# A change to a kernel

A Trainium2 kernel in Tile. Each change is traced through the code before it is run; then its result is given, and at the end why.

## The inputs

From the reference program:

~~~python
kernel_name = 'mk_conv_seq_d4_conv_nchw96_9845b7'
~~~

The reference program's inputs, by name, type and shape:

~~~text
x: float32 [64, 96, 28, 28]
L0_conv_r_w1: float32 [24, 96]
L0_conv_r_b1: float32 [24]
L0_conv_r_w2: float32 [4, 24]
L0_conv_r_b2: float32 [4]
L0_conv_exp_w: float32 [576, 96]
L0_conv_bn1_g: float32 [576]
L0_conv_bn1_b: float32 [576]
L0_conv_bn1_m: float32 [576]
L0_conv_bn1_v: float32 [576]
L0_conv_dw_w: float32 [4, 576, 5, 5]
L0_conv_bn2_g: float32 [576]
L0_conv_bn2_b: float32 [576]
L0_conv_bn2_m: float32 [576]
L0_conv_bn2_v: float32 [576]
L0_conv_se_w1: float32 [24, 576]
L0_conv_se_b1: float32 [24]
L0_conv_se_w2: float32 [576, 24]
L0_conv_se_b2: float32 [576]
L0_conv_pw_w: float32 [4, 96, 576]
L0_conv_bn3_g: float32 [96]
L0_conv_bn3_b: float32 [96]
L0_conv_bn3_m: float32 [96]
L0_conv_bn3_v: float32 [96]
L1_conv_w1: float32 [576, 96, 1, 1]
L1_conv_g1: float32 [576]
L1_conv_b1: float32 [576]
L1_conv_m1: float32 [576]
L1_conv_v1: float32 [576]
L1_conv_wd: float32 [576, 1, 3, 3]
L1_conv_g2: float32 [576]
L1_conv_b2: float32 [576]
L1_conv_m2: float32 [576]
L1_conv_v2: float32 [576]
L1_conv_w3: float32 [96, 576, 1, 1]
L1_conv_g3: float32 [96]
L1_conv_b3: float32 [96]
L1_conv_m3: float32 [96]
L1_conv_v3: float32 [96]
L2_conv_ln_g: float32 [96]
L2_conv_ln_b: float32 [96]
L2_conv_p1_w: float32 [96, 96]
L2_conv_p1_b: float32 [96]
L2_conv_p2_in_w: float32 [96, 96]
L2_conv_p2_in_b: float32 [96]
L2_conv_p2_dw_w: float32 [96, 1, 3, 3]
L2_conv_p2_dw_b: float32 [96]
L2_conv_A_log: float32 [96, 16]
L2_conv_Dp: float32 [96]
L2_conv_x_proj_w: float32 [38, 96]
L2_conv_dt_proj_w: float32 [96, 6]
L2_conv_dt_proj_b: float32 [96]
L2_conv_n2_g: float32 [96]
L2_conv_n2_b: float32 [96]
L2_conv_ca_w1: float32 [12, 96]
L2_conv_ca_b1: float32 [12]
L2_conv_ca_w2: float32 [96, 12]
L2_conv_ca_b2: float32 [96]
L3_conv_w1: float32 [576, 96, 1, 1]
L3_conv_g1: float32 [576]
L3_conv_b1: float32 [576]
L3_conv_m1: float32 [576]
L3_conv_v1: float32 [576]
L3_conv_wd: float32 [576, 1, 3, 3]
L3_conv_g2: float32 [576]
L3_conv_b2: float32 [576]
L3_conv_m2: float32 [576]
L3_conv_v2: float32 [576]
L3_conv_w3: float32 [96, 576, 1, 1]
L3_conv_g3: float32 [96]
L3_conv_b3: float32 [96]
L3_conv_m3: float32 [96]
L3_conv_v3: float32 [96]
~~~

## The kernel

This version passes the check below. Parts that the changes do not touch are left out, as marked.

~~~python
from contextlib import ExitStack
import numpy as np
import concourse.bass as bass
import concourse.tile as tile
from concourse import mybir
from concourse._compat import with_exitstack
F32 = mybir.dt.float32
AF = mybir.ActivationFunctionType
ALU = mybir.AluOpType
AX = mybir.AxisListType
PSUM = bass.MemoryType.PSUM
P = 128
C = 96
HID = 576
HW = 784
HALF = 392
NT = 5
E = 4
RH = 24
NS = 16
R = 6
MID = 12
SEQ = 196
LSEQ = 197
J = 3
NQ = 4
# ... lines 27 to 32 stand in the diff
    def add(self, name, a, once=False):
        self.parts[once].append((name, np.asarray(a, dtype=np.float32)))
    def array(self):
        cols, self.at = [], {}
        for once in (False, True):
            n = 0
            for name, a in self.parts[once]:
                self.at[name] = (once, n, a.shape)
                v = np.zeros((P, int(np.prod(a.shape[1:]))), np.float32)
                v[: a.shape[0]] = a.reshape(a.shape[0], -1)
                cols.append(v)
                n += v.shape[1]
            if not once:
                self.keep = n
        return np.concatenate(cols, axis=1)
def _lanes(a):
    out = np.zeros((P, NT) + a.shape[1:], np.float32)
    for t in range(4):
        out[:, t] = a[t * P : (t + 1) * P]
    out[:64, 4] = a[4 * P :]
    out[64:, 4] = a[4 * P :]
    return out
def _rows(v):
    return np.tile(np.asarray(v)[None, :], (P, 1))
def _pack_bn(p, name, ins, g, b, m, v, lanes):
    for k, key in zip("gbmv", (g, b, m, v)):
        a = ins[key]
        p.add(f"{name}{k}", lanes(a) if lanes else a[:, None], once=True)
def _groups(a, cb):
    nb = 64 // cb
    v = np.broadcast_to(a.reshape((NG, nb, 1, cb) + a.shape[1:]), (NG, nb, 2, cb) + a.shape[1:])
    return np.moveaxis(v.reshape((NG, P) + a.shape[1:]), 0, 1)
def _parity(cb):
    lane = np.arange(P) // cb % 2
    return 0.5 * np.stack([lane == 0, lane == 1], axis=1).astype(np.float32)
def _taps(w, cb):
    k = w.shape[1]
    v = w.reshape(HID // cb, cb, k, k)
    out = np.zeros((cb, k + 1, HID // cb, k, 2), np.float32)
    for o in range(2):
        for ky in range(k):
            out[:, ky + o, :, :, o] = v[:, :, ky].transpose(1, 0, 2)
    return _pairs(out.reshape((k + 1) * cb, HID // cb, k, 2), cb)
def _pairs(a, cb):
    rest = a.shape[1:]
    return a.reshape(cb, -1, 2, *rest).swapaxes(0, 1).reshape(-1, *rest)
def pack_l0(ins):
    q = {k[len("L0_conv_") :]: np.asarray(v) for k, v in ins.items() if k.startswith("L0_conv_")}
    p = Pack()
    p.add("r_w1", q["r_w1"].T)
    p.add("r_b1", q["r_b1"][:, None])
    p.add("r_w2", q["r_w2"].T)
    p.add("r_b2", _rows(q["r_b2"]))
    p.add("w1", q["exp_w"].T)
    _pack_bn(p, "bn1", q, "bn1_g", "bn1_b", "bn1_m", "bn1_v", _lanes)
# ... lines 88 to 105 stand in the diff
    return p
def experts(ins):
    w = np.asarray(ins["L0_conv_pw_w"]).transpose(0, 2, 1).reshape(E, NG, 2, 2, 16, C)
    return np.ascontiguousarray(w.transpose(0, 2, 4, 3, 1, 5).reshape(P, 2 * NG * C), dtype=np.float32)
def pack_l1(ins, layer):
    pre = f"L{layer}_conv_"
    q = {k[len(pre) :]: np.asarray(v) for k, v in ins.items() if k.startswith(pre)}
# ... lines 113 to 122 stand in the diff
    q = {k[len("L2_conv_") :]: np.asarray(v) for k, v in ins.items() if k.startswith("L2_conv_")}
    p = Pack()
    for name in ("ln_g", "ln_b", "Dp", "ca_b2"):
        p.add(name, q[name][:, None], once=True)
    for name in ("p1_b", "p2_dw_b", "n2_g", "n2_b", "ca_b1"):
        p.add(name, q[name][:, None])
    p.add("p1", q["p1_w"].T)
    p.add("p2", np.concatenate([q["p2_in_w"].T, q["p2_in_b"][None, :]]))
    dw = np.zeros((4, 32, J, 3, 2, 32), np.float32)
    ch = np.arange(32)
    for o in range(2):
        for ky in range(3):
            dw[ky + o, ch, :, :, o, ch] = q["p2_dw_w"][:, 0, ky].reshape(J, 32, 3).transpose(1, 0, 2)
    p.add("dw", dw.reshape(P, -1))
    alog = q["A_log"].reshape(J, 32, NQ, 4)
    p.add("A", alog.transpose(1, 3, 2, 0).reshape(P, NQ * J), once=True)
    xp = np.zeros((C, 48), np.float32)
    order = np.arange(NS).reshape(2, 2, 4).transpose(0, 2, 1).reshape(NS)
    xp[:, :NS] = q["x_proj_w"][R : R + NS][order].T
    xp[:, 32 : 32 + NS] = q["x_proj_w"][R + NS :][order].T
    p.add("xp", xp)
    p.add("xdt", q["x_proj_w"][:R], once=True)
    wdt = np.zeros((C + 1, C), np.float32)
    wdt[:R] = q["dt_proj_w"].T
    wdt[C] = q["dt_proj_b"]
    p.add("wdt", wdt, once=True)
    p.add("ca1", q["ca_w1"].T)
    p.add("ca2", q["ca_w2"].T)
    p.add("sel", np.repeat(np.eye(32, dtype=np.float32), 4, axis=0))
    p.add("ones", np.full((C, C), 1.0 / C, np.float32))
    return p
PE, ACT, DVE, POOL, SP = "PE", "ACT", "DVE", "POOL", "SP"
EXP, LN, SILU = "exp", "ln", "silu"
ENGINE = {
    mybir.EngineType.PE: PE,
    mybir.EngineType.Activation: ACT,
    mybir.EngineType.DVE: DVE,
    mybir.EngineType.Pool: POOL,
    mybir.EngineType.SP: SP,
}
# ... lines 163 to 169 stand in the diff
        self.pool, self.ap, self.users, self.left, self.end = pool, None, 0, 0, 0.0
    def __call__(self):
        return self.ap
class Op:
    pass
class Plan:
    AHEAD = 45.0
    HOP = {PE: 1.0, DVE: 0.6, ACT: 0.4, POOL: 0.4, SP: 0.2}
# ... lines 178 to 182 left out
    WARM, WINDOW = 0.7, 3.4
    GRACE = {PE: 0.3, ACT: 0.2, DVE: 0.25, POOL: 0.25, SP: 0.0}
# ... lines 185 to 189 left out
    def buf(self, pool):
        return Buf(pool)
    def op(self, engine, cost, fn, r=(), w=(), due=None, table=None, nbytes=0, after=(), land=None, lock=False):
        o = Op()
        o.engine, o.cost, o.fn, o.table, o.nbytes = engine, cost, fn, table, nbytes
        o.land, o.lock = land, lock or engine == POOL
        kind = self.k.kinds.setdefault((fn.__code__, self.tag), len(self.k.kinds))
        o.due = (self.due if due is None else due) + (DUE[kind] if kind < len(DUE) else 0.0)
        o.n = len(self.ops)
        o.bufs = [b for b in (*r, *w) if isinstance(b, Buf)]
        o.allocs = []
        o.target = None
        deps, order = set(), set()
        for key in r:
            if key in self.writer:
                deps.add(self.writer[key])
        for key in w:
            if key in self.writer:
                deps.add(self.writer[key])
            elif isinstance(key, Buf):
                o.allocs.append(key)
                if engine == PE and key.pool == "ps":
                    o.target = key
                if key.pool not in self.ANY_ORDER:
                    order.add(self.latest.get(key.pool, o))
                    self.latest[key.pool] = o
            deps.update(self.readers.get(key, ()))
        for key in after:
            order.update(self.readers.get(key, ()))
            if key in self.writer:
                order.add(self.writer[key])
        for key in r:
            self.readers.setdefault(key, set()).add(o)
        for key in w:
            self.writer[key] = o
            self.readers[key] = set()
        deps.discard(o)
        order -= deps | {o}
        o.out, o.wait, o.ready = [], len(deps) + len(order), 0.0
        for d in deps:
            d.out.append((o, True))
        for d in order:
            d.out.append((o, False))
        for b in set(o.bufs):
            b.left += 1
        self.ops.append(o)
    def run(self, start=0.0):
# ... lines 237 to 239 left out
        table, dma, left, lock, ahead = None, start, len(self.ops), start, None
        used = []
# ... lines 242 to 244 left out
        last = {}
# ... lines 246 to 256 left out
        while left:
# ... lines 258 to 285 left out
            if o.table and o.table != table:
                cost += self.TABLE
                table = o.table
            o.fill = 0.0
            if e == PE:
                lo = t - self.WINDOW
                used = [(max(a, lo), b) for a, b in used if b > lo]
# ... lines 293 to 317 left out
            for d, data in o.out:
                d.wait -= 1
                if data:
                    d.ready = max(d.ready, end + (self.HOP[d.engine] if d.engine != e or o.nbytes else 0.0))
                if not d.wait:
                    queue[d.engine].append(d)
            self.emit(o, last)
        self.span = max(free.values())
        self.free = free
    def emit(self, o, last):
# ... lines 328 to 332 left out
        for i in bb.instructions[n:]:
# ... lines 334 to 337 left out
            if e in last:
                self.k.tc.add_manual_dep(
                    i,
                    last[e].name,
                    mybir.DependencyInfo(mybir.DependencyClass.NoSync, mybir.DependencyReason.DATA),
                    reason="plan",
                )
            if o.behind:
                self.k.tc.add_manual_dep(
                    i,
                    o.behind.last.name,
# ... lines 349 to 352 left out
            last[e] = o.last = i
GRACE_KEYS = (PE, ACT, DVE, POOL, SP)
class Consts:
    def __init__(self, keep, once, at):
        self.tiles, self.at = (keep, once), at
    def __call__(self, name):
        once, off, shape = self.at[name]
        n = int(np.prod(shape[1:]))
        ap = self.tiles[once][: shape[0], off : off + n]
        if len(shape) == 3:
            ap = ap.rearrange("p (a b) -> p a b", a=shape[1])
        elif len(shape) == 4:
            ap = ap.rearrange("p (a b c) -> p a b c", a=shape[1], b=shape[2])
        return ap
class Kernel:
# ... lines 368 to 389 stand in the diff
        du=(1, [P, 512]),
    )
    def __init__(self, ctx, tc, x, out, blobs, packs):
        self.tc, self.nc = tc, tc.nc
        nc = tc.nc
        self.x = x.rearrange("n c h w -> n c (h w)")
        self.out = out.rearrange("n c h w -> n c (h w)")
        pool = lambda name, bufs, **kw: ctx.enter_context(tc.tile_pool(name=name, bufs=bufs, **kw))
# ... lines 398 to 404 stand in the diff
        with self.tc.tile_pool(name="fold", bufs=2) as fold:
            engines = (nc.sync, nc.scalar, nc.sync, nc.scalar)
            self.c = []
            for i, (blob, p) in enumerate(zip(blobs, packs)):
                keep = self.tile([P, p.keep], f"blob{i}")
                once = fold.tile([P, blob.shape[1] - p.keep], F32, name=f"once{i}", bufs=1)
                engines[i].dma_start(keep, blob[:, : p.keep])
                engines[i].dma_start(once, blob[:, p.keep :])
                self.c.append(Consts(keep, once, p.at))
            with self.tc.tile_pool(name="fold_ps", bufs=1, space=PSUM) as banks:
                self.setup(fold, banks)
        self.slots = {name: n for name, (n, _) in self.POOLS.items()}
        work, psum = pool("work", 1), pool("psum", 1, space=PSUM)
        self.pools = {name: psum if name in ("ps", "y", "du") else work for name in self.POOLS}
        self.b = pool("terms", 1, space=PSUM).tile([P, 1024], F32, name="b")
        self.nc.vector.memset(self.b, 0.0)
        self.plan, self.kinds = None, {}
# ... lines 422 to 430 left out
    def tile(self, shape, name):
        return self.cpool.tile(shape, F32, name=name)
# ... lines 433 to 437 left out
    def bn(self, c, name, eps, key):
# ... lines 439 to 441 left out
        scale = self.tile(shape, f"{key}_{name}s")
        bias = self.tile(shape, f"{key}_{name}b")
        self.rsqrt(scale, v, eps, bias)
        nc.vector.tensor_tensor(scale, scale, g, ALU.mult)
        nc.vector.tensor_tensor(bias, m, scale, ALU.mult)
        nc.vector.tensor_tensor(bias, b, bias, ALU.subtract)
        return scale, bias
    def row_of(self, banks, scale, eye, name):
        nc = self.nc
        nc.vector.tensor_scalar(eye[1], eye[0], scale, None, ALU.mult)
        ps = banks.tile([P, 512], F32, name=name)
        nc.tensor.matmul(ps[:, :C], self.ones[:C], eye[1], start=True, stop=True)
        return ps[:, :C]
    def fold_bn3(self, row, w3):
        k = w3.shape[1]
        self.nc.vector.tensor_tensor(w3, w3, row.rearrange("p (a o) -> p a o", a=1).to_broadcast([P, k, C]), ALU.mult)
    def spread_taps(self, out, taps, mask):
        k, n = taps.shape
        cb = mask.shape[1]
        self.nc.gpsimd.tensor_tensor(
            out,
            taps.rearrange("k (n a) -> k n a", a=1).to_broadcast([k, n, cb]),
            mask.rearrange("k (a c) -> k a c", a=1).to_broadcast([k, n, cb]),
            ALU.mult,
        )
    def setup(self, fold, banks):
# ... lines 468 to 472 left out
        self.mhalf = self.tile([P, NG], "mhalf")
        nc.vector.memset(self.mhalf, -0.5)
        self.ones = fold.tile([P, P], F32, name="ones", bufs=1)
        nc.vector.memset(self.ones, 1.0)
        self.bn1_0 = self.bn(c0, "bn1", 1e-3, "l0")
        self.bn2_0 = self.bn(c0, "bn2", 1e-3, "l0")
        s3, self.b3_0 = self.bn(c0, "bn3", 1e-3, "l0")
        eye = c0("eye"), fold.tile([C, C], F32, name="diagonal", bufs=2)
        row = self.row_of(banks, s3, eye, "fold_row0")
        self.w3_0 = self.tile([P, 2, NG, C], "w3_0")
        w3 = self.w3_0.rearrange("p i g o -> p (i g o)")
        nc.sync.dma_start(w3, self.experts)
        self.fold_bn3(row, w3.rearrange("p (k o) -> p k o", o=C))
        self.ir = {}
        for layer, c in ((1, c1), (3, c3)):
            k = f"l{layer}"
            bn1 = self.bn(c, "bn1", 1e-5, k)
            bn2 = self.bn(c, "bn2", 1e-5, k)
            s3, b3 = self.bn(c, "bn3", 1e-5, k)
# ... lines 492 to 503 stand in the diff
        nc.vector.tensor_copy(self.wdelta[:C], ps[:C, :C])
        nc.vector.tensor_copy(self.wdelta[C:], c2("wdt")[C:])
        ps = banks.tile([P, 512], F32, name="fold_ps")
        nc.tensor.matmul(ps[:C, :1], c2("p1"), c2("ln_b"), start=True, stop=True)
        nc.vector.tensor_tensor(c2("p1_b"), c2("p1_b"), ps[:C, :1], ALU.add)
        ps = banks.tile([P, 512], F32, name="fold_ps2")
# ... lines 510 to 526 left out
        self.dd = self.tile([C, 3, 2, SEQ], "dd")
        self.bc = self.tile([48, HALF], "bc")
# ... lines 529 to 531 left out
        self.bcd = [self.dpool.tile([48, HALF], F32, name=f"bcd{i}") for i in range(2)]
        self.ddd = [self.dpool.tile([C, 3 * HALF], F32, name=f"ddd{i}") for i in range(2)]
# ... lines 534 to 540 left out
        self.ex = {(i, k): self.dpool.tile([HID, 2, 16, 32], F32, name=f"ex{i}_{k}") for i in range(3) for k in (3, 5)}
        for t in self.ex.values():
            nc.sync.dma_start(t[4 * P :].rearrange("c o r w -> c (o r w)"), self.pads[0][:64].rearrange("c o r w -> c (o r w)"))
        self.npad = self.ndecay = 0
    def job(self, layer, t, ex):
        if layer == 0:
# ... lines 547 to 556 stand in the diff
        pl.tag = d["layer"]
        w1 = d["c"]("w1")
        scale, bias = d["bn1"]
        def evict(dst, ps, t):
            dst = dst[:, ::-1] if d["k"] == 3 else dst
            nc.scalar.activation(
                dst,
                ps()[:, :HALF].rearrange("p (r o w) -> p o r w", o=2, w=28),
                d["func"],
                bias=bias[:, t : t + 1],
                scale=scale[:, t : t + 1],
            )
        for t in range(4):
# ... lines 570 to 572 left out
            for h in range(2):
                ps = pl.buf("ps")
                def mm(ps=ps, t=t, h=h):
                    nc.tensor.matmul(
                        ps()[:, :HALF], w1[:, t * P : t * P + P], x[:, h * HALF : (h + 1) * HALF], start=True, stop=True
                    )
                pl.op(PE, 0.68, mm, r=d["keys"], w=[ps], after=[("pad", i, h)])
                pl.op(
                    ACT, 0.68, lambda ps=ps, t=t, h=h, pad=pad: evict(pad[:, :, 1 + 7 * h : 8 + 7 * h, 2:30], ps, t),
                    r=[ps], w=[("pad", i, h)], table=d["table"],
                )
            def send(t=t, pad=pad):
                src, dst = (v.rearrange("p o r w -> p o (r w)") for v in (pad, ex[P * t : P * t + P]))
                if d["k"] == 3:
                    src = bass.AP(src.tensor, src.offset, [src.ap[0], [512 + 32, 2], [1, 480]])
                    dst = dst[:, :, :480]
                nc.scalar.dma_start(dst, src)
            pl.op(
                ACT, 0.35, send,
                r=[("pad", i, 0), ("pad", i, 1)], w=[("ex", d["exkey"], t)], nbytes=524288, land=3.5,
            )
            yield
            pl.tag = d["layer"]
        ps, pad = pl.buf("ps"), self.hpad
        def mm():
            for h in range(2):
                nc.tensor.matmul(
                    ps()[64 * h : 64 * h + 64, :HALF],
                    w1[:, 4 * P :],
                    x[:, h * HALF : (h + 1) * HALF],
                    start=True,
                    stop=True,
                )
        def store():
            for h in range(2):
                dst = ex[4 * P :, :, 1 + 7 * h : 8 + 7 * h].rearrange("p o r w -> p o (r w)")
                if d["k"] == 3:
                    dst = bass.AP(dst.tensor, dst.offset, [dst.ap[0], [512 - 32, 2], [1, 224]])
                nc.scalar.dma_start(dst, pad[64 * h : 64 * h + 64].rearrange("p o r w -> p o (r w)"))
        pl.op(PE, 0.68, mm, r=d["keys"], w=[ps], after=["hpad"])
# ... lines 613 to 702 stand in the diff
        if d["layer"] == 0:
# ... lines 704 to 735 stand in the diff
        nc, pl, c = self.nc, self.plan, d["c"]
        rw, hdb, ps, pt, pk = pl.buf("rw"), pl.buf("hdb"), pl.buf("ps"), pl.buf("ps"), pl.buf("ps")
        kern = d["kern"] = pl.buf("kern")
        mix = d["mix"] = pl.buf("mix")
        pl.op(DVE, 0.97, lambda: nc.vector.tensor_reduce(rw()[:C, 9:10], d["x"], AX.X, ALU.add), r=d["keys"], w=[rw])
        pl.op(
            PE, 0.2, lambda: nc.tensor.matmul(ps()[:RH, :1], c("r_w1"), rw()[:C, 9:10], start=True, stop=True),
            r=[rw], w=[ps],
        )
        pl.op(
            ACT, 0.35,
            lambda: nc.scalar.activation(
                hdb(), ps()[:RH, :1].to_broadcast([RH, P]), AF.Relu, bias=c("r_b1"), scale=1.0 / HW
# ... lines 749 to 751 left out
        pl.op(
            PE, 0.2, lambda: nc.tensor.matmul(pt()[:, :E], hdb(), c("r_w2"), start=True, stop=True), r=[hdb], w=[pt]
# ... lines 754 to 759 left out
        pl.op(DVE, 0.6, top, w=[pt, rw])
        pl.op(ACT, 0.21, lambda: nc.scalar.activation(pt()[:, :E], pt()[:, :E], AF.Exp), w=[pt], table=EXP)
        def weights():
# ... lines 763 to 765 left out
            nc.vector.scalar_tensor_tensor(rw()[:, :4], lg, m, c("emask"), ALU.mult, ALU.mult, accum_out=rw()[:, 10:11])
        pl.op(DVE, 0.75, weights, r=[pt], w=[rw])
        pl.op(
            ACT, 0.3, lambda: nc.scalar.activation(mix(), c("smask"), AF.Copy, scale=rw()[:, 10:11]), r=[rw], w=[mix]
        )
        def kernels():
            for t in range(3):
                nc.tensor.matmul(pk()[32 * t : 32 * t + 32, :360], mix()[:, 64:], c("dw")[:, t], start=True, stop=True)
        pl.op(PE, 0.65, kernels, r=[mix], w=[pk])
        pl.op(ACT, 0.58, lambda: nc.scalar.copy(kern(), pk()[:96, :360]), r=[pk], w=[kern])
# ... lines 776 to 793 stand in the diff
        pl.op(PE, 0.5, excite, r=[sc], w=[ps])
        banks = []
        for lo, hi in ((0, 5), (5, NG)):
            n = hi - lo
            bank = pl.buf("ps")
            acc = lambda bank=bank, n=n: bank()[:, : n * C].rearrange("p (g o) -> p g o", g=n)
            def mixed(lo=lo, hi=hi, bank=bank):
                for b in range(4):
                    nc.tensor.matmul(
                        bank()[32 * b : 32 * b + 32, : (hi - lo) * C],
                        d["mix"]()[:, 32 * (b // 2) : 32 * (b // 2) + 32],
                        self.w3_0[:, b % 2, lo:hi].rearrange("p g o -> p (g o)"),
# ... lines 806 to 808 left out
            pl.op(PE, 0.17 * n, mixed, r=[d["mix"]], w=[bank], after=[sc])
            banks.append((lo, hi, bank, acc))
        v = lambda: sc()[:, 2 * NG : 3 * NG]
        pl.op(DVE, 0.2, lambda: nc.vector.tensor_tensor(v(), ps()[:, 8 : 8 + NG], c("se_b2"), ALU.add), r=[ps], w=[sc])
        def gate():
            nc.scalar.activation(v(), v(), AF.Tanh, scale=0.5)
            for o in range(2):
                par = c("parity")[:, o : o + 1]
                nc.scalar.activation(sc()[:, o * NG : o * NG + NG], v(), AF.Identity, bias=par, scale=par)
        pl.op(ACT, 0.7, gate, w=[sc], table=SILU)
        for lo, hi, bank, acc in banks:
            for o in range(2):
                pl.op(
                    DVE, 0.58,
                    lambda o=o, lo=lo, hi=hi, acc=acc: nc.vector.tensor_tensor(
                        wp()[:, o, lo:hi],
                        acc(),
                        sc()[:, o * NG + lo : o * NG + hi].rearrange("p (g a) -> p g a", a=1).to_broadcast([P, hi - lo, C]),
                        ALU.mult,
                    ),
                    r=[sc, bank], w=[wp],
                )
        return wp
    SHARE = {0: 1.5, 1: 1.0, 3: 1.0}
    def convs(self, base, span, jobs, first=None, ahead=None):
        pl = self.plan
        total = sum(self.SHARE[d["layer"]] for d, _ in jobs)
        start = base
        if first is None:
# ... lines 838 to 840 left out
            if jobs[0][0]["layer"] == 0:
                self.routing(jobs[0][0])
        for i, (d, after) in enumerate(jobs):
            length = span * self.SHARE[d["layer"]] / total
            units = NG if d["layer"] == 0 else 5
            nxt = jobs[i + 1][0] if i + 1 < len(jobs) else ahead
            gen = None
            at = lambda f: start + length * f
# ... lines 849 to 870 left out
        nc, pl, ones = self.nc, self.plan, self.c[2]("ones")
        gs, ps, ps2 = pl.buf("gs"), pl.buf("ps"), pl.buf("ps")
# ... lines 873 to 887 left out
        pl.op(DVE, 1.05, stats, r=key, w=[gs])
        pl.op(PE, 0.25, lambda: nc.tensor.matmul(ps()[:C, :2], ones, mv()[:, :, 0], start=True, stop=True), r=[gs], w=[ps])
        pl.op(ACT, 0.7, deviations, r=[ps], w=[gs])
        pl.op(PE, 0.4, second, r=[gs], w=[ps2])
# ... lines 892 to 895 left out
        pl.op(POOL, 1.2, power, w=[gs])
# ... lines 897 to 904 left out
    def head(self, q):
        nc, pl, c, i2 = self.nc, self.plan, self.c[2], q["i"]
        pl.tag = "head"
# ... lines 908 to 910 left out
        gs, scale, bias, _ = self.group_norm([q["xkey"]], q["x"])
# ... lines 912 to 916 left out
        pl.op(ACT, 1.1, norm, r=[gs, q["xkey"]], w=["hn"])
        banks = [pl.buf("ps"), pl.buf("ps")]
# ... lines 919 to 929 left out
        pl.op(PE, 1.3, shifted, r=["hn"], w=banks)
# ... lines 931 to 933 left out
        pl.op(ACT, 1.2, keep, r=banks, w=["p2"])
        ps = pl.buf("ps")
        def taps(ps=ps):
# ... lines 937 to 947 left out
        pl.op(PE, 2.2, taps, r=["p2"], w=[ps])
        pl.op(
            ACT, 0.6,
            lambda ps=ps: nc.scalar.activation(
# ... lines 952 to 954 left out
                bias=c("p2_dw_b"),
# ... lines 956 to 958 left out
        ps = pl.buf("ps")
# ... lines 960 to 967 left out
        ps, ps2 = pl.buf("ps"), pl.buf("ps")
# ... lines 969 to 976 left out
        def bc(ps=ps):
            nc.scalar.copy(self.bc, ps()[:48, :HALF])
        inner = lambda k: self.dd[:, k]
        pl.op(ACT, 0.5, bc, r=[ps], w=["bc"])
# ... lines 981 to 1001 left out
        nc, pl = self.nc, self.plan
# ... lines 1003 to 1005 left out
    def scans(self, q, at):
        nc, pl, c, i2 = self.nc, self.plan, self.c[2], q["i"]
        pl.tag = None
# ... lines 1009 to 1016 left out
            def f():
                for u in range(2):
                    for j in range(J):
                        nc.tensor.matmul(
                            y()[32 * j : 32 * j + 32, :HALF],
                            c("sel"),
                            ys[j]()[:, 2 * u : 2 * u + 2],
                            start=(k == 0 and u == 0),
                            stop=(k == 1 and u == 1),
                        )
# ... lines 1027 to 1029 left out
        terms = b.rearrange("p (i l) -> p i l", i=4)[:, :, :SEQ]
        image = lambda t: t.rearrange("p (i l) -> p i l", i=2)
        rows = lambda t: t.rearrange("p i (r w) -> p i r w", w=14)
        turned = lambda t: t.rearrange("p i (w r) -> p i r w", w=14)
        def pooled(cost, r, out, op, x, y=None, turned=False, c=None):
            def f():
                vs = [t()[:, :, :SEQ] for t in (out, x, y) if t]
                if turned:
                    vs = [v.rearrange(p, w=14) for v, p in zip(vs, ("p i (r w) -> p i w r",) + ("p i (w r) -> p i w r",) * 2)]
                if c:
                    vs = [v.rearrange("p i l -> p (i l)") for v in vs] + [c().rearrange("p u l -> p (u l)")]
                nc.gpsimd.tensor_tensor(*vs, op)
            pl.op(POOL, cost, f, r=r, w=[out])
        dd = {}
        for k in range(2):
# ... lines 1045 to 1050 left out
            for j in range(J):
# ... lines 1052 to 1055 left out
                def decay(fs=fs, d=dd[j], k=k, j=j):
                    for u in range(2):
                        at = (2 * k + u) * J + j
                        nc.scalar.activation(
# ... lines 1060 to 1062 left out
                            scale=self.A[:, at : at + 1],
# ... lines 1064 to 1103 left out
    def tail(self, q):
        nc, pl, c, a, u = self.nc, self.plan, self.c[2], q["a"], q["u"]
        pl.tag = "tail"
# ... lines 1107 to 1113 left out
        scale, bias = lambda: room()[:, :2], lambda: room()[:, 2:4]
# ... lines 1115 to 1117 left out
        pl.op(ACT, 0.45, affine, w=[gs])
        cz, pa, pc, pd = pl.buf("cz"), pl.buf("ps"), pl.buf("ps"), pl.buf("ps")
        prod = lambda: pa()[:C, :HALF]
        def norm():
            for i in range(2):
                nc.scalar.activation(
# ... lines 1124 to 1126 left out
                    bias=bias()[:, i : i + 1],
                    scale=scale()[:, i : i + 1],
                )
        pl.op(ACT, 1.1, norm, r=[gs, q["ukey"]], w=[pa])
# ... lines 1131 to 1134 left out
        pl.op(DVE, 0.95, gated, r=[q["akey"], pa], w=[q["ukey"], cz])
# ... lines 1136 to 1147 left out
        pl.op(ACT, 0.5, sigmoid, r=[pd], w=[cz], table=EXP)
# ... lines 1149 to 1158 left out
        pl.op(DVE, 0.82, gate, r=[q["ukey"], cz], w=[q["xkey"]], lock=True)
    def mamba(self, t, base, span, more):
        pl = self.plan
        qs = [self.half(t, h) for h in range(2)]
        n = NQ * J
        at = lambda i: base + span * i / (2 * n)
        for h, q in enumerate(qs):
# ... lines 1166 to 1173 left out
            pl.due = at(h * n + n) - 2.0
            self.tail(q)
        yield
    def slot(self, i, t, load, store, expanded=True, last=0, lead=0.0):
        nc, pl, base, span = self.nc, self.plan, i * self.T, self.T
        keys = lambda t: [("x", t % 4, h) for h in range(2)]
        m = self.mamba(t, base - lead, span, last < 2)
        next(m)
        jobs = []
        if last < 2:
            jobs.append((self.job(1, t + 1, 0), None))
        if last < 1:
            jobs.append((self.job(0, t + 2, 1), None))
        if store is not None:
            jobs.append(
                (self.job(3, t - 1, 2), lambda: pl.op(SP, 0.4, lambda: nc.sync.dma_start(store, self.xt[(t - 1) % 4]), r=keys(t - 1), nbytes=301056))
            )
        ahead = self.job(1, t + 2, 0) if last < 1 else None
        follows = store is None
# ... lines 1193 to 1196 left out
        if load is not None:
            pl.due = base + span - 10.0
            pl.op(SP, 0.4, lambda: nc.sync.dma_start(self.xt[(t + 3) % 4], load), w=keys(t + 3), nbytes=301056)
        for _ in m:
            pass
    def opening(self):
        pl = self.plan
        first, second, other, ahead = self.job(0, 0, 1), self.job(1, 0, 1), self.job(0, 1, 2), self.job(1, 1, 0)
# ... lines 1205 to 1208 left out
        def units(d, us, due, each):
            for i, u in enumerate(us):
                pl.due = due + each * i - 14.0
                self.load(d, u)
                pl.due = due + each * i
                self.depthwise(d, u)
        def project(d, due):
            pl.due = due
            self.project(d)
        expand(first, -150.0)
        self.routing(first)
        units(first, range(4), -150.0, 5.0)
        expand(other, -140.0)
# ... lines 1222 to 1234 stand in the diff
        self.plan = Plan(self)
        return self.plan
@with_exitstack
def mk_conv_seq_kernel(ctx, tc, x, out, blobs, packs):
    k = Kernel(ctx, tc, x, out, blobs, packs)
    n = k.x.shape[0]
    at = lambda v, i: v[bass.ds(i, 1)].rearrange("n c l -> (n c) l")
    pl = k.block()
# ... lines 1243 to 1245 left out
    with tc.For_i(0, (n - 4) // 8, 1) as it:
        pl = k.block()
        for j in range(8):
            k.slot(j, 1 + j, at(k.x, it * 8 + 4 + j), at(k.out, it * 8 + j))
        pl.run()
    pl = k.block()
    left = 3 + (n - 4) % 8
    for j in range(left):
        load = k.x[n - left + 3 + j] if j < left - 3 else None
        k.slot(
            j, 1 + j, load, k.out[n - left - 1 + j], expanded=j < left - 1, last=max(0, j + 3 - left)
        )
    k.convs(left * k.T, 30.0, [(k.job(3, left, 0), None)])
    pl.op(SP, 0.4, lambda: k.nc.sync.dma_start(k.out[n - 1], k.xt[3]), r=[("x", 3, h) for h in range(2)])
    pl.run()
def kernel(**inputs):
# ... lines 1262 to 1265 left out
    arrays = {"x_dram": np.ascontiguousarray(inputs["x"])}
    for i, p in enumerate(packs):
# ... lines 1268 to 1278 left out
~~~

## The check

Each version is built for the chip and then run in the instruction-level simulator with its race detector on. The run must end, and the outputs must be finite and agree with the reference within bounds. A version can fail by a data race, a semaphore race, a deadlock, NaN or inf, wrong values, a read of memory that it has not written, or a refusal by the build. The simulator fills memory that was never written with NaN and refuses most reads of bytes that still belong to an earlier tile. Tile gives a tile its slot at its first write; tiles of one tag take their slots in the order in which the code first writes them, while other ready work may be reordered; a deadlock over slots is found when the kernel is built. The race detector takes semaphore waits and drains, with what follows from them, as order. Queue order serves between TensorE's matmuls and transposes, except in the row-tile case below; on another engine it does not order a compute instruction's write after an earlier compute instruction's read, whatever the distance. It also counts as data races, when nothing orders them, two engines on one PSUM bank and 32-partition quadrant, reads included; two matmuls from different row tiles of one tiling mode into one bank and quadrant; and two Pool instructions in which different Q7 cores both read or both write the same 16 partitions, the cores being counted from each operand's start partition. A wait on an engine's compute instruction covers its earlier compute instructions. Most reads of SBUF or PSUM bytes last written under another tensor's name are refused, padding included.

## Change 1, to the kernel above

~~~diff
--- before.py
+++ after.py
@@ -27,6 +27,8 @@
 LP = 2 * LSEQ
 NG = 9
 CHAN = 1024
+CB = 16
+TAPS = 24 * CB
 class Pack:
     def __init__(self):
         self.parts = {False: [], True: []}
@@ -88,18 +90,18 @@
     _pack_bn(p, "bn2", q, "bn2_g", "bn2_b", "bn2_m", "bn2_v", lambda a: _groups(a, 16))
     dw = np.stack([_taps(q["dw_w"][e].reshape(HID, 5, 5), 16).reshape(3, 32, 360) for e in range(E)])
     p.add("dw", dw.transpose(0, 2, 1, 3).reshape(P, 3, 360))
-    w2 = np.zeros((2, 5, RH, P), np.float32)
-    w2.reshape(10, RH, P)[:NG] = _groups(q["se_w2"], 16).transpose(1, 2, 0)
-    p.add("w2", w2.transpose(1, 2, 0, 3).reshape(5 * RH, 2, P))
-    p.add("zmask", np.repeat(np.eye(5, dtype=np.float32), RH, axis=0))
+    w2 = np.zeros((3, 4, RH, P), np.float32)
+    w2.reshape(12, RH, P)[:NG] = _groups(q["se_w2"], 16).transpose(1, 2, 0)
+    p.add("w2", w2.transpose(1, 2, 0, 3).reshape(4 * RH, 3, P))
+    p.add("zmask", np.repeat(np.eye(4, dtype=np.float32), RH, axis=0))
     c = np.arange(P) % 32
     spread = np.concatenate([np.tile(np.arange(16), 2), np.tile(np.arange(16), 2) + 16, np.arange(32)])
     p.add("smask", (c[:, None] == spread[None, :]).astype(np.float32))
     p.add("emask", np.repeat(np.eye(E, dtype=np.float32), 32, axis=0))
     p.add("mask", _pairs(np.repeat(np.eye(16, dtype=np.float32), 6, axis=0), 16))
     p.add("parity", _parity(16))
-    p.add("se_w1", np.tile(_groups(q["se_w1"].T, 16), (1, 1, 5)))
-    p.add("se_b1", np.tile(q["se_b1"], 5)[:, None])
+    p.add("se_w1", np.tile(_groups(q["se_w1"].T, 16), (1, 1, 4)))
+    p.add("se_b1", np.tile(q["se_b1"], 4)[:, None])
     p.add("se_b2", _groups(q["se_b2"], 16))
     p.add("eye", np.eye(C, dtype=np.float32), once=True)
     _pack_bn(p, "bn3", q, "bn3_g", "bn3_b", "bn3_m", "bn3_v", None)
@@ -113,10 +115,17 @@
     p = Pack()
     p.add("w1", q["w1"][:, :, 0, 0].T)
     _pack_bn(p, "bn1", q, "g1", "b1", "m1", "v1", _lanes)
-    p.add("dw", _taps(q["wd"].reshape(HID, 3, 3), 32).reshape(P, 18 * 6), once=True)
-    p.add("mask", _pairs(np.repeat(np.eye(32, dtype=np.float32), 4, axis=0), 32), once=True)
-    _pack_bn(p, "bn2", q, "g2", "b2", "m2", "v2", _lanes)
-    p.add("w3", _lanes(q["w3"][:, :, 0, 0].T))
+    taps = np.zeros((2, 64, 5, 24), np.float32)
+    for g, t in enumerate(np.split(_taps(q["wd"].reshape(HID, 3, 3), 16), NG, axis=1)):
+        taps[g % 2, :, g // 2] = t.reshape(64, 24)
+    p.add("dw", taps.reshape(P, 5 * 24), once=True)
+    p.add("mask", np.tile(_pairs(np.repeat(np.eye(16, dtype=np.float32), 4, axis=0), 16), (2, 1)), once=True)
+    _pack_bn(p, "bn2", q, "g2", "b2", "m2", "v2", lambda a: _groups(a, 16))
+    w3 = _groups(q["w3"][:, :, 0, 0].T, 16)
+    out = np.zeros((4, 2, CB, 2, NG, C), np.float32)
+    for o in range(2):
+        out[:, o, :, o] = w3.reshape(4, 2, CB, NG, C)[:, o]
+    p.add("w3", out.reshape(P, 2 * NG, C))
     _pack_bn(p, "bn3", q, "g3", "b3", "m3", "v3", None)
     return p
 def pack_l2(ins):
@@ -163,7 +172,8 @@
 DUE = (
     0, 0, 0, 0, 0, 0, 0, 0, 0, 0, 0, 0, 0, 0, 0, 0, 0, 0, 0, 0, 0, 0, 0, 0, 0, 0, 0, 0, 0, 0, 0, 0, 0, 0, 0, 0, 0, 0,
     0, 0, 0, 0, 0, 0, 0, 0, 0, 0, 0, 0, 0, 0, 0, 0, 0, 0, 0, 0, 0, 0, 0, 0, 0, 0, 0, 0, 0, 0, 0, 0, 0, 0, 0, 0, 0, 0,
-    0, 0, 0, 0, 0, 0, 0, 0, 0, 0, 0, 0, 0, 0, 0, 0, 0, 0, 0, 0, 0, 0, 0,
+    0, 0, 0, 0, 0, 0, 0, 0, 0, 0, 0, 0, 0, 0, 0, 0, 0, 0, 0, 0, 0, 0, 0, 0, 0, 0, 0, 0, 0, 0, 0, 0, 0, 0, 0, 0, 0, 0,
+    0, 0, 0, 0, 0, 0, 0, 0, 0, 0, 0, 0, 0, 0, 0, 0,
 )
 class Buf:
     def __init__(self, pool):
@@ -368,22 +378,22 @@
     T = 134.0
     POOLS = dict(
         rep=(3, [P, 4, 14, 32]),
-        wd=(3, [P, 768]),
-        acc=(14, [P, HALF]),
+        wd=(3, [P, 40 * CB]),
+        acc=(12, [P, HALF]),
         h=(2, [P, 4, LSEQ]),
         g=(3, [P, 4, LSEQ]),
         yc=(3, [P, 4, SEQ]),
         B=(2, [P, 2, HALF]),
         C=(2, [P, 2, HALF]),
-        dd=(4, [P, 3, HALF]),
+        dd=(3, [P, 3, HALF]),
         gs=(3, [C, 32]),
         wp=(1, [P, 2, NG, C]),
         kern=(1, [96, NG * 40]),
         rw=(3, [P, 16]),
         hdb=(1, [RH, P]),
         sums=(3, [P, NG]),
-        sc=(2, [P, 3 * NG + 6]),
-        mix=(3, [P, 96]),
+        sc=(2, [P, 3 * NG + 5]),
+        mix=(2, [P, 96]),
         cz=(2, [C, 8]),
         ps=(4, [P, 512]),
         y=(1, [P, 512]),
@@ -398,7 +408,7 @@
         self.cpool = pool("consts", 1)
         self.dpool = pool("dram", 1, space=bass.MemoryType.DRAM)
         *blobs, self.experts = blobs
-        self.taps = {l: self.dpool.tile([5, P, 768], F32, name=f"taps{l}") for l in (1, 3)}
+        self.taps = {l: self.dpool.tile([5, P, TAPS], F32, name=f"taps{l}") for l in (1, 3)}
         self.xt = [self.tile([C, HW], f"x{i}") for i in range(4)]
         for i in range(4):
             nc.sync.dma_start(self.xt[i], self.x[i])
@@ -492,12 +502,9 @@
             self.fold_bn3(self.row_of(banks, s3, eye, f"fold_row{layer}"), c("w3"))
             self.ir[layer] = dict(c=c, bn1=bn1, bn2=bn2, b3=b3)
             for u in range(5):
-                n = 24 if u < 4 else 12
-                t = fold.tile([P, 768], F32, name="taps")
-                self.spread_taps(
-                    t[:, : 32 * n].rearrange("k (n c) -> k n c", c=32), c("dw")[:, 24 * u : 24 * u + n], c("mask")
-                )
-                nc.sync.dma_start(self.taps[layer][u][:, : 32 * n], t[:, : 32 * n])
+                t = fold.tile([P, TAPS], F32, name="taps")
+                self.spread_taps(t.rearrange("k (n c) -> k n c", c=CB), c("dw")[:, 24 * u : 24 * u + 24], c("mask"))
+                nc.sync.dma_start(self.taps[layer][u], t)
         self.wdelta = self.tile([C + 1, C], "wdelta")
         ps = banks.tile([P, 512], F32, name="fold_ps0")
         nc.tensor.matmul(ps[:C, :C], c2("xdt"), c2("wdt")[:R], start=True, stop=True)
@@ -547,10 +554,10 @@
             d = dict(c=self.c[0], bn1=self.bn1_0, bn2=self.bn2_0, b3=self.b3_0)
         else:
             d = self.ir[layer]
-        k, cb, func, table = (5, 16, AF.Silu, SILU) if layer == 0 else (3, 32, AF.Relu, None)
+        k, func, table = (5, AF.Silu, SILU) if layer == 0 else (3, AF.Relu, None)
         return dict(
             d, layer=layer, x=self.xt[t % 4], keys=[("x", t % 4, h) for h in range(2)],
-            k=k, cb=cb, func=func, table=table, ex=self.ex[ex, k], exkey=(ex, k), accs=[],
+            k=k, func=func, table=table, ex=self.ex[ex, k], exkey=(ex, k), accs=[],
         )
     def expand(self, d):
         nc, pl, x, ex = self.nc, self.plan, d["x"], d["ex"]
@@ -613,90 +620,75 @@
         pl.op(ACT, 0.68, lambda: evict(pad[:, :, :, 2:30], ps, 4), r=[ps], w=["hpad"], table=d["table"])
         pl.op(ACT, 0.7, store, r=["hpad"], w=[("ex", d["exkey"], 4)], nbytes=230000, land=3.2)
         yield
-    def rows(self, d, rep, ch, n):
-        nc, k, cb = self.nc, d["k"], d["cb"]
-        src = d["ex"][ch : ch + n * cb].rearrange("(b c) o r w -> (c o) b (r w)", b=n)
-        for i in range((k + 1) // 2):
-            nc.sync.dma_start(
-                rep()[2 * cb * i : 2 * cb * (i + 1), :n].rearrange("l b r w -> l b (r w)"), src[:, :, 32 * i : 32 * i + 448]
-            )
+    def rows(self, d, rep, ch, sets):
+        nc, k = self.nc, d["k"]
+        for h in range(sets):
+            src = d["ex"][ch + 64 * h : ch + 64 * h + 64].rearrange("(b c) o r w -> (c o) b (r w)", b=4)
+            for i in range((k + 1) // 2):
+                lane = 64 * h + 2 * CB * i
+                nc.sync.dma_start(
+                    rep()[lane : lane + 2 * CB].rearrange("l b r w -> l b (r w)"), src[:, :, 32 * i : 32 * i + 448]
+                )
     def load(self, d, u):
-        nc, pl, k, cb, layer = self.nc, self.plan, d["k"], d["cb"], d["layer"]
+        nc, pl, k, layer = self.nc, self.plan, d["k"], d["layer"]
         pl.tag = layer
-        if layer == 0:
-            ch, n = 64 * u, 4
-        else:
-            ch, n = P * u, 4 if u < 4 else 2
+        sets = 2 if layer != 0 and u < 4 else 1
+        ch = 64 * u if layer == 0 else P * u
         rep, wd = pl.buf("rep"), pl.buf("wd")
-        pl.op(
-            SP, 0.32 * (k + 1), lambda: self.rows(d, rep, ch, n),
-            r=[("ex", d["exkey"], ch // P)], w=[rep], nbytes=(k + 1) * cb * n * 1792, land=4.2 if n == 4 and k == 3 else 2.8,
-        )
-        m = n * k * 2
-        lanes = (k + 1) * cb
+        n = sets * (k + 1)
+        pl.op(
+            SP, 0.32 * n, lambda: self.rows(d, rep, ch, sets),
+            r=[("ex", d["exkey"], ch // P)], w=[rep], nbytes=n * CB * 4 * 1792, land=4.2 if sets == 2 else 2.8,
+        )
+        lanes = n * CB
         def spread():
             self.spread_taps(
-                wd()[:lanes, : m * cb].rearrange("k (n c) -> k n c", c=cb), d["kern"]()[:, 40 * u : 40 * u + 40], d["c"]("mask")
+                wd()[:lanes].rearrange("k (n c) -> k n c", c=CB), d["kern"]()[:, 40 * u : 40 * u + 40], d["c"]("mask")
             )
         if layer == 0:
             pl.op(POOL, 1.45, spread, r=[d["kern"]], w=[wd])
         else:
             pl.op(
-                SP, 0.55, lambda: nc.sync.dma_start(wd()[:, : m * cb], self.taps[layer][u][:, : m * cb]),
-                w=[wd], nbytes=P * m * cb * 4,
+                SP, 0.55, lambda: nc.sync.dma_start(wd()[:lanes, :TAPS], self.taps[layer][u][:lanes]),
+                w=[wd], nbytes=lanes * TAPS * 4,
             )
         d.setdefault("units", {})[u] = rep, wd
     def depthwise(self, d, u):
-        nc, pl, k, cb = self.nc, self.plan, d["k"], d["cb"]
+        nc, pl, k = self.nc, self.plan, d["k"]
         pl.tag = d["layer"]
         rep, wd = d["units"][u]
         scale, bias = d["bn2"]
         off = k // 2
-        def conv(ps, lo, b, dx, o):
-            w = wd()[: (k + 1) * cb].rearrange("k (n c) -> k n c", c=cb)
-            i = (b * k + dx) * 2
-            w = w[:, i : i + 2].rearrange("k o c -> k (o c)") if o is None else w[:, i + o]
-            nc.tensor.matmul(
-                ps()[lo : lo + 32, :HALF],
-                w,
-                rep()[: (k + 1) * cb, b, :, 2 - off + dx : 30 - off + dx],
-                start=(dx == 0),
-                stop=(dx == k - 1),
+        sets = 2 if d["layer"] != 0 and u < 4 else 1
+        lanes = (k + 1) * CB
+        banks, accs = [pl.buf("ps") for h in range(sets)], [pl.buf("acc") for h in range(sets)]
+        d["accs"] += accs
+        if d["layer"] == 0 and u == 0:
+            d["sums"] = pl.buf("sums")
+        sums = d.get("sums")
+        def mm():
+            for dx in range(k):
+                for b in range(4):
+                    for h, ps in enumerate(banks):
+                        at = (b * k + dx) * 2 * CB
+                        nc.tensor.matmul(
+                            ps()[32 * b : 32 * b + 32, :HALF],
+                            wd()[64 * h : 64 * h + lanes, at : at + 2 * CB],
+                            rep()[64 * h : 64 * h + lanes, b, :, 2 - off + dx : 30 - off + dx],
+                            start=(dx == 0),
+                            stop=(dx == k - 1),
+                        )
+        def evict(ps, at, acc):
+            kw = dict(accum_out=sums()[:, at : at + 1]) if sums else {}
+            nc.scalar.activation(
+                acc(), ps()[:, :HALF], d["func"], bias=bias[:, at : at + 1], scale=scale[:, at : at + 1], **kw
             )
-        def evict(ps, at, acc, lo=0, n=P, sums=None):
-            def f():
-                kw = dict(accum_out=sums()[:, at : at + 1]) if sums else {}
-                nc.scalar.activation(
-                    acc()[lo : lo + n],
-                    ps()[lo : lo + n, :HALF],
-                    d["func"],
-                    bias=bias[lo : lo + n, at : at + 1],
-                    scale=scale[lo : lo + n, at : at + 1],
-                    **kw,
-                )
-            pl.op(ACT, 0.88 if sums else 0.68, f, r=[ps], w=[acc] + ([sums] if sums else []), table=d["table"])
-        if d["layer"] == 0:
-            ps, acc = pl.buf("ps"), pl.buf("acc")
-            if u == 0:
-                d["sums"] = pl.buf("sums")
-            def mm():
-                for dx in range(k):
-                    for b in range(4):
-                        conv(ps, 32 * b, b, dx, None)
-            pl.op(PE, 3.45, mm, r=[rep, wd], w=[ps, acc])
-            d["accs"].append(acc)
-            evict(ps, u, acc, sums=d["sums"])
-            return
-        accs = [pl.buf("acc") for o in range(2 if u < 4 else 1)]
-        d["accs"] += accs
-        for o, acc in enumerate(accs):
-            ps = pl.buf("ps")
-            def mm(o=o, ps=ps):
-                for dx in range(k):
-                    for b in range(4):
-                        conv(ps, 32 * b, b if u < 4 else b % 2, dx, o if u < 4 else b // 2)
-            pl.op(PE, 2.1, mm, r=[rep, wd], w=[ps, *accs] if o == 0 else [ps], after=accs if o else ())
-            evict(ps, u, acc)
+        pl.op(PE, 0.69 * k, mm, r=[rep, wd], w=[*banks, *accs])
+        for h, (ps, acc) in enumerate(zip(banks, accs)):
+            pl.op(
+                ACT, 0.88 if sums else 0.68, lambda ps=ps, acc=acc, h=h: evict(ps, u if sums else 2 * u + h, acc),
+                r=[ps], w=[acc] + ([sums] if sums else []), table=d["table"],
+            )
     def project(self, d):
         nc, pl, accs = self.nc, self.plan, d["accs"]
         pl.tag = d["layer"]
@@ -704,32 +696,21 @@
             wp = self.squeeze_excite(d)
             terms = lambda o, g: (wp()[:, o, g], accs[g]())
         else:
-            wp = "none"
-            w3 = d["c"]("w3")
-            def terms(o, i):
-                if i < 4:
-                    return w3[:, i], accs[2 * i + o]()
-                return w3[64 * o : 64 * o + 64, 4], accs[8]()[64 * o : 64 * o + 64]
+            w3, wp = d["c"]("w3"), "none"
+            terms = lambda o, g: (w3[:, NG * o + g], accs[g]())
         banks = [pl.buf("ps") for o in range(2)]
-        def part(o, i):
-            w, a = terms(o, i)
-            nc.tensor.matmul(banks[o]()[:C, :HALF], w, a, start=(i == 0), stop=(i == (8 if d["layer"] == 0 else 4)))
-        def mm(o):
-            for i in range(len(accs) if d["layer"] == 0 else 4):
-                part(o, i)
-        def last():
-            for o in range(2):
-                part(o, 4)
+        def mm(lo):
+            for g in range(lo, lo + 3):
+                for o in range(2):
+                    w, a = terms(o, g)
+                    nc.tensor.matmul(banks[o]()[:C, :HALF], w, a, start=(g == 0), stop=(g == NG - 1))
         def add(o):
             xs = d["x"].rearrange("c (r o w) -> c o r w", o=2, w=28)[:, o]
             nc.vector.scalar_tensor_tensor(
                 xs, banks[o]()[:C, :HALF].rearrange("c (r w) -> c r w", w=28), d["b3"], xs, ALU.add, ALU.add
             )
-        for o in range(2):
-            used = accs if d["layer"] == 0 else accs[o:8:2]
-            pl.op(PE, 0.67 * len(used), lambda o=o: mm(o), r=[*used, wp], w=[banks[o]])
-        if d["layer"] != 0:
-            pl.op(PE, 0.75, last, r=[accs[8]], w=banks)
+        for lo in range(0, NG, 3):
+            pl.op(PE, 0.67 * 6, lambda lo=lo: mm(lo), r=[*(accs[lo : lo + 3] if lo else accs), wp], w=banks)
         for o in range(2):
             pl.op(DVE, 0.65, lambda o=o: add(o), r=[banks[o], *d["keys"]], w=d["keys"])
     def routing(self, d):
@@ -776,18 +757,18 @@
     def squeeze_excite(self, d):
         nc, pl, c = self.nc, self.plan, d["c"]
         sums, sc, ps, wp = d["sums"], pl.buf("sc"), pl.buf("ps"), pl.buf("wp")
-        n5 = 5 * RH
-        z = lambda: sc()[:n5, 3 * NG : 3 * NG + 1]
+        n4 = 4 * RH
+        z = lambda: sc()[:n4, 3 * NG : 3 * NG + 1]
         def squeeze():
             for g in range(NG):
-                nc.tensor.matmul(ps()[:n5, :1], c("se_w1")[:, g], sums()[:, g : g + 1], start=(g == 0), stop=(g == NG - 1))
+                nc.tensor.matmul(ps()[:n4, :1], c("se_w1")[:, g], sums()[:, g : g + 1], start=(g == 0), stop=(g == NG - 1))
         pl.op(PE, 1.2, squeeze, r=[sums], w=[ps])
         def hidden():
-            nc.scalar.activation(z(), ps()[:n5, :1], AF.Silu, bias=c("se_b1"), scale=1.0 / HW)
-            nc.scalar.activation(sc()[:n5, 3 * NG + 1 :], c("zmask"), AF.Copy, scale=z())
+            nc.scalar.activation(z(), ps()[:n4, :1], AF.Silu, bias=c("se_b1"), scale=1.0 / HW)
+            nc.scalar.activation(sc()[:n4, 3 * NG + 1 :], c("zmask"), AF.Copy, scale=z())
         pl.op(ACT, 0.6, hidden, r=[ps], w=[sc], table=SILU)
         def excite():
-            for i, (lo, n) in enumerate(((0, 5), (5, 4))):
+            for i, (lo, n) in enumerate(((0, 4), (4, 4), (8, 1))):
                 nc.tensor.matmul(
                     ps()[:, 8 + lo : 8 + lo + n], c("w2")[: n * RH, i], sc()[: n * RH, 3 * NG + 1 : 3 * NG + 1 + n], start=True, stop=True
                 )
@@ -1222,13 +1203,13 @@
         self.routing(other)
         units(first, range(4, NG), -130.0, 5.0)
         project(first, -105.0)
-        units(other, range(5), -103.0, 5.0)
+        units(other, range(3), -103.0, 5.0)
         expand(second, -85.0)
         units(second, range(5), -68.0, 4.0)
         project(second, -48.0)
         pl.due = -46.0
         self.head(self.half(0, 0))
-        units(other, range(5, NG), -44.0, 5.0)
+        units(other, range(3, NG), -44.0, 5.0)
         project(other, -24.0)
         expand(ahead, -18.0)
     def block(self):
~~~

### Trace

1. The hunks in the diff's order.
 - Constants: `CB = 16`, `TAPS = 384`.
 - `pack_l0`: `w2` goes from (120, 2, 128) to (96, 3, 128), `zmask` to (96, 4), `se_w1` and `se_b1` to 96 wide.
 - `pack_l1`: `dw` (128, 120), `mask` (128, 16), `bn2` (128, 9), `w3` (128, 18, 96).
 - `DUE` gets more zeros.
 - `POOLS`: wd 768 to 640 columns, acc 14 to 12, dd 4 to 3, sc 33 to 32 columns, mix 3 to 2.
 - `self.taps` in DRAM and the fold tile `taps`: 384 columns.
 - `job`: `cb` dropped.
 - `rows`, `load`, `depthwise`, `project`: layers 1 and 3 use 64-lane sets, two PSUM banks per unit (one at u=4), nine accs.
 - `squeeze_excite`: three excite matmuls.
 - `opening`: `other` is split at 3 units.

2. Packing of w2. (3,4,24,128) viewed as 12 rows takes 9 groups; group g is i = g//4, j = g%4. The transpose puts it at rows 24j, column block i. `excite` runs (0,4), (4,4), (8,1): K = 96, 96, 24. The third writes ps column 16, and `v` reads 8:17. `sc` columns: z at 27, masked copies 28:32, total 32. `squeeze` has M = 4·24 = 96 and `hidden` reads 96 rows. Closed.

3. Do K=24 and K=96 matmuls into one bank count as a row-tile conflict? K=96 needs the full row extent and K=24 fits a 32-row tile, so they are different tiling modes. Only one matmul uses the small mode, so no two different row tiles of one mode meet here. The old `last` (K=64 after K=128 into the same banks) mixed modes likewise, but the closing fact is the check's wording: one tiling mode. The third `start=True` clears bits, not data (the Trainium skill, PSUM page), and the first two groups are already finished. Closed.

4. Packing of layers 1 and 3. `_taps(..., 16)` gives (64, 36, 3, 2), split into nine (64,4,3,2), each 24 columns in (b, dx, o) order. `taps[g % 2, :, g // 2]` puts even groups on lanes 0:64 and odd ones on 64:128. Column 24u of `dw` is unit u; 5·24 = 120. `mask` is the 64-lane pair order tiled twice. After `spread_taps` the free index is (b, dx, o, c), so `at = (b * k + dx) * 2 * CB` addresses 32 columns ordered o·16+c. The largest end is (3·3+2)·32+32 = 384 for k=3 and (3·5+4)·32+32 = 640 for k=5. Both fit.

5. Row layout. `_pairs` makes the lane 32i + 2c + (ky%2). `rows` writes lanes `64*h + 32*i` onward from `"(b c) o r w -> (c o) b (r w)"`, which is lane 2c+o with b on the free side and a shift of i rows. The two agree. The highest free position for k=3 is 32+448 = 480, and `send` writes exactly `:480`. For h=1 the channels start at 128u+64, inside the tile's 128, covered by the key `ch // P`. At u=4, channels 512:576, sets = 1. Closed.

6. Are all read bytes written? Layer 1, u=0: four DMAs fill rep lanes 0:128, wd DMA fills `[:128, :384]`. u=4: two DMAs fill 0:64, wd `[:64, :384]`, and `mm` reads only h=0, lanes 0:64. Layer 0: three DMAs fill 0:96, the Pool product writes `wd()[:96]` over all 640 columns, and reads stop at 96. Columns of rep read are 1:31 for k=3, 0:32 for k=5, inside 32. The DRAM taps are written whole, `self.taps[layer][u]` from `t`. Closed.

7. PSUM in `mm`. h=0 runs on rows 0:64 into banks[0], h=1 on rows 64:128 into banks[1]. For dx=0, b=0 the pair is (rows 0, bank A), (rows 64, bank B), both on quadrant 0 but different banks. b=3 uses quadrant 3. Per bank and quadrant, start is at dx=0, stop at dx=2, and no other group enters. The four column tiles fill all 128 partitions, which the evict reads. Could bank A get row tile 64 next while row tile 0 still writes? The evict reads A after those writes, and the slot goes to the next tile only after that read, so the PE wait on ACT orders it. The weight and moving operands both start at 64h, as the row position requires.

8. Arithmetic of the evict. acc partition is 32b+16o+c for channel 16b+c of group 2u+h. `_groups` gives bn2 in that same lane order; `at` is 2u+h, at most 8 of 9 columns. `mhalf` is `[P, NG]`, already wide enough. For layer 0 `sums` is set at u=0 before `d.get`, and reused at later units, including `other` after its pause.

9. `project`. `out[:, o, :, o] = ...[:, o]` has shape (4,16,9,96) on both sides. Flattened, the lane is 32b+16o+c and the column block is 9·o+g, as in `w3[:, NG * o + g]`. Lanes of the other parity are zero, and accs there are finite evicted values. `fold_bn3` takes k = 18 and broadcasts the row; one PSUM input, legal on VectorE. Trips: lo=0 starts both banks, lo=3 continues, lo=6 stops at g=8. Each op lists the accs that it reads, and the first lists all nine, so the two banks are not held while some acc is still missing.

10. Slots of acc. Opening: nine of `first`, freed by its project; three of `other`; nine of `second`, total 12 of 12. `project(second)` then needs only ps, frees nine, and `other` takes six. With the old split, five plus nine would not fit, so the changed split matches. In steady state nine belong to a job and three can be ahead; the job's project never needs a later job's acc. `ANY_ORDER` is left out, so the allocation chain for acc cannot be confirmed.

11. Slots of ps, mix, dd. A two-bank depthwise takes both banks in one op, as `head` does, and holds none while waiting. `squeeze_excite` holds three at most before project, all released by ACT or DVE ops that need no bank. mix: `first` and `other` together make two in the opening, and the older is released by `mixed` in project(first). dd: three j values need three; the printed lines show `dd[j]` indexed by j only. The rest of `scans` and `convs` is left out, so nothing further is claimed there.

12. Space in bytes per partition, persistent plus work. Up: w3 2·13·384 = 9984, w2 512, bn2 tiles 64 (128 if rounded to 32). Down: wd 1536, acc 3136, dd 4704, mix 384, se_w1 864, sc 8 (64 rounded), zmask 4. Net about −70 either way. The fold pool's taps buffers shrink by 3072 in total, while the consts grow by about 9.7 KiB; work is not yet open then, and its rep, acc and wd alone take 21504+18816+7680. The fold phase's total cannot be formed from the printed lines. PSUM is 4+1+1+2 = 8 banks, unchanged.

13. Engines and names. `spread_taps` operands start at partition 0, so Q7 cores keep their own partitions between successive Pool products. `cb` is removed from the dict, and all printed users of it are rewritten. `DUE` is guarded by `kind < len(DUE)`.

14. Weighing. No fault is met in the printed lines. The riskiest new access is the pair of 64-row tiles running together, closed by `for h, ps in enumerate(banks)`, which gives each row tile its own bank. Next are the exact 12 acc slots, closed by `units(other, range(3), ...)`. What remains is slot behaviour in omitted planner and scan lines with fewer dd and mix buffers. The forecast is a pass.

Verdict before the run: it passes the check (chance of passing: 83 in 100).

### Result

The version passed the check.

## Why change 1 passed

A near version was refused by the build:

~~~text
ValueError: Not enough space for pool "work" with 111.53125 kb per partition, max_allocated=0 in MemoryType.SB. There was 107.84375 kb per partition left
  Pool allocated at kernel.py:404
  line 1251, in kernel: mk_conv_seq_kernel(
~~~

From that version to this one (the hunks that bear on the fault; 3 others are left out):

~~~diff
--- before.py
+++ after.py
@@ -91,8 +91,8 @@
     dw = np.stack([_taps(q["dw_w"][e].reshape(HID, 5, 5), 16).reshape(3, 32, 360) for e in range(E)])
     p.add("dw", dw.transpose(0, 2, 1, 3).reshape(P, 3, 360))
-    w2 = np.zeros((2, 5, RH, P), np.float32)
-    w2.reshape(10, RH, P)[:NG] = _groups(q["se_w2"], 16).transpose(1, 2, 0)
-    p.add("w2", w2.transpose(1, 2, 0, 3).reshape(5 * RH, 2, P))
-    p.add("zmask", np.repeat(np.eye(5, dtype=np.float32), RH, axis=0))
+    w2 = np.zeros((3, 4, RH, P), np.float32)
+    w2.reshape(12, RH, P)[:NG] = _groups(q["se_w2"], 16).transpose(1, 2, 0)
+    p.add("w2", w2.transpose(1, 2, 0, 3).reshape(4 * RH, 3, P))
+    p.add("zmask", np.repeat(np.eye(4, dtype=np.float32), RH, axis=0))
     c = np.arange(P) % 32
     spread = np.concatenate([np.tile(np.arange(16), 2), np.tile(np.arange(16), 2) + 16, np.arange(32)])
@@ -101,6 +101,6 @@
     p.add("mask", _pairs(np.repeat(np.eye(16, dtype=np.float32), 6, axis=0), 16))
     p.add("parity", _parity(16))
-    p.add("se_w1", np.tile(_groups(q["se_w1"].T, 16), (1, 1, 5)))
-    p.add("se_b1", np.tile(q["se_b1"], 5)[:, None])
+    p.add("se_w1", np.tile(_groups(q["se_w1"].T, 16), (1, 1, 4)))
+    p.add("se_b1", np.tile(q["se_b1"], 4)[:, None])
     p.add("se_b2", _groups(q["se_b2"], 16))
     p.add("eye", np.eye(C, dtype=np.float32), once=True)
@@ -377,5 +380,5 @@
         rep=(3, [P, 4, 14, 32]),
         wd=(3, [P, 40 * CB]),
-        acc=(14, [P, HALF]),
+        acc=(12, [P, HALF]),
         h=(2, [P, 4, LSEQ]),
         g=(3, [P, 4, LSEQ]),
@@ -390,6 +393,6 @@
         hdb=(1, [RH, P]),
         sums=(3, [P, NG]),
-        sc=(2, [P, 3 * NG + 6]),
-        mix=(3, [P, 96]),
+        sc=(2, [P, 3 * NG + 5]),
+        mix=(2, [P, 96]),
         cz=(2, [C, 8]),
         ps=(4, [P, 512]),
@@ -754,16 +758,16 @@
         nc, pl, c = self.nc, self.plan, d["c"]
         sums, sc, ps, wp = d["sums"], pl.buf("sc"), pl.buf("ps"), pl.buf("wp")
-        n5 = 5 * RH
-        z = lambda: sc()[:n5, 3 * NG : 3 * NG + 1]
+        n4 = 4 * RH
+        z = lambda: sc()[:n4, 3 * NG : 3 * NG + 1]
         def squeeze():
             for g in range(NG):
-                nc.tensor.matmul(ps()[:n5, :1], c("se_w1")[:, g], sums()[:, g : g + 1], start=(g == 0), stop=(g == NG - 1))
+                nc.tensor.matmul(ps()[:n4, :1], c("se_w1")[:, g], sums()[:, g : g + 1], start=(g == 0), stop=(g == NG - 1))
         pl.op(PE, 1.2, squeeze, r=[sums], w=[ps])
         def hidden():
-            nc.scalar.activation(z(), ps()[:n5, :1], AF.Silu, bias=c("se_b1"), scale=1.0 / HW)
-            nc.scalar.activation(sc()[:n5, 3 * NG + 1 :], c("zmask"), AF.Copy, scale=z())
+            nc.scalar.activation(z(), ps()[:n4, :1], AF.Silu, bias=c("se_b1"), scale=1.0 / HW)
+            nc.scalar.activation(sc()[:n4, 3 * NG + 1 :], c("zmask"), AF.Copy, scale=z())
         pl.op(ACT, 0.6, hidden, r=[ps], w=[sc], table=SILU)
         def excite():
-            for i, (lo, n) in enumerate(((0, 5), (5, 4))):
+            for i, (lo, n) in enumerate(((0, 4), (4, 4), (8, 1))):
                 nc.tensor.matmul(
                     ps()[:, 8 + lo : 8 + lo + n], c("w2")[: n * RH, i], sc()[: n * RH, 3 * NG + 1 : 3 * NG + 1 + n], start=True, stop=True
@@ -1200,5 +1204,5 @@
         units(first, range(4, NG), -130.0, 5.0)
         project(first, -105.0)
-        units(other, range(5), -103.0, 5.0)
+        units(other, range(3), -103.0, 5.0)
         expand(second, -85.0)
         units(second, range(5), -68.0, 4.0)
@@ -1206,5 +1210,5 @@
         pl.due = -46.0
         self.head(self.half(0, 0))
-        units(other, range(5, NG), -44.0, 5.0)
+        units(other, range(3, NG), -44.0, 5.0)
         project(other, -24.0)
         expand(ahead, -18.0)
~~~

The tightest point is SBUF space. `w3` at 2·9·96 columns adds 4992 bytes for each of layers 1 and 3.

The near version's "work" pool, with each tile rounded up to 32 bytes, sums to 114208 bytes. That is the message's 111.53125 kb. It had 107.84375 kb, 110432 bytes, so it was 3776 over.

Going to this version:
- `acc=(12, [P, HALF])` saves 3136.
- `mix=(2, [P, 96])` saves 384.
- `sc` at `3 * NG + 5` saves 64 after rounding.

The pool becomes 110624 bytes, still 192 above the old room. The repacking for four groups closes that: `se_w1` shrinks by 864 and `zmask` by 4, while `w2` grows by 512. The constants fall by 356 bytes, 352 or 384 after rounding, leaving 160 or 192 bytes spare.

Twelve acc slots suffice in the opening because `units(other, range(3), -103.0, 5.0)` leaves nine for `second`; the old five plus nine would need 14. That deadlock with 12 slots was not run. The deciding limit comes from the message, the sizes from the code.

On a chip. No chip run of this version is shown, and a pass in the simulator leaves that open.

The trace in hindsight. The forecast was right. Step 12 decided the space question: its net of about −70 bytes against the passing kernel recounts to −76 unrounded and −64 rounded. Step 10 decided the slots.

Step 12 has one false number: "the consts grow by about 9.7 KiB". The growth is 9984 + 512 + 64 − 864 − 4 = 9692 bytes, 9756 with rounded bn2 tiles, about 9.5 KiB.

Steps 10 and 11 rested partly on left-out planner and scan lines: the allocation order of acc, the three `dd` buffers, and the steady-state use. The pass settles these in the build and the simulator, as well as the fold phase's space that step 12 left open.

To carry over. When a change widens resident constants and pays by cutting pool buffers, add both sides in bytes with each tile's rounding, and count the live buffers of the cut tag through the opening schedule.
